# A change to a kernel

A Trainium2 kernel in raw Bass. Each change is traced through the code before it is run; then its result is given, and at the end why.

## The inputs

From the reference program:

~~~python
kernel_name = 'mk_perceiver_d1_seqx_r4_5efe26'
~~~

The reference program's inputs, by name, type and shape:

~~~text
x: float32 [1, 256, 512]
ctx_2048: float32 [1, 4096, 512]
mask_BxS2_bk0: bool [1, 4096]
L0_attn_w_qkv: float32 [512, 1536]
L0_attn_w_out: float32 [512, 512]
L0_attn_q_gain: float32 [16]
L0_ffn_gate_w: float32 [512, 64]
L0_ffn_gate_proj_w: float32 [64, 512, 192]
L0_ffn_up_proj_w: float32 [64, 512, 192]
L0_ffn_down_proj_w: float32 [64, 192, 512]
~~~

## The kernel

This version passes the check below. Parts that the changes do not touch are left out, as marked.

~~~python
import numpy as np
import concourse.bass as bass
from concourse import mybir
from contextlib import ExitStack
F32 = mybir.dt.float32
BF16 = mybir.dt.bfloat16
F32R = mybir.dt.float32r
I32 = mybir.dt.int32
U8 = mybir.dt.uint8
ALU = mybir.AluOpType
ACT = mybir.ActivationFunctionType
AX = mybir.AxisListType
P = 128
TOK, D = 256, 512
TH = TOK // P
DC = D // P
# ... lines 17 to 20 left out
HEADS, HD = 16, 32
HG = 4
EXP_N, TOPK, INTER = 64, 8, 192
TEAM = 4
TEAMS = EXP_N // TEAM
BLK = P // TEAM
RING = 4
LAPS = TEAMS // RING
EARLY = 3
FIXED = EARLY * TEAM
LATE = TEAMS - EARLY
AHEAD = 20000
MAIN_I = P
TAIL_I = INTER - MAIN_I
EPS_LN, EPS_UNIT = 1e-5, 1e-6
# ... lines 36 to 41 stand in the diff
    es = ExitStack()
    with es:
        def sb(name, shape, dt=F32):
            return es.enter_context(nc.sbuf_tensor(name, shape, dt))
        def sem(name):
            return es.enter_context(nc.semaphore(name))
        psum = es.enter_context(nc.psum_tensor("psum", [P, 8, 512], F32))
        bank = [psum[:, i, :] for i in range(8)]
        ident = sb("ident", [P, P])
        ident_b = sb("ident_b", [P, P], BF16)
        causal_b = sb("causal_b", [P, 3, P], BF16)
        order_row = sb("order_row", [EXP_N, EXP_N])
        order_col = sb("order_col", [EXP_N, 1])
        turn_row = sb("turn_row", [EXP_N, EXP_N])
        warm = sb("warm", [1, 1])
        side = sb("side", [P, 2])
        lane = sb("lane", [P, TEAM])
# ... lines 59 to 66 stand in the diff
        ones_f = sb("ones_f", [P, HD])
        later_b = sb("later_b", [P, TH, TOK], BF16)
        col_i = sb("col_i", [P, 1])
        row8 = sb("row8", [NG, NG])
        x_sb = sb("x_sb", [P, TH, D])
        xn = sb("xn", [P, TH, D])
        xnT = sb("xnT", [P, DC, TOK])
# ... lines 74 to 86 left out
        after = sb("after", [NG, 1])
        before = sb("before", [NG, 1])
        plan = sb("plan", [1, 16], I32)
        any_valid = sb("any_valid", [P, 1])
        GU_W = DC * INTER
        DOWN_AT = 2 * GU_W
        TAIL_AT = DOWN_AT + D
        SLOT_W = TAIL_AT + D // 2
        TEAM_W = TEAM * SLOT_W
        store = sb("store", [P, RING * TEAM_W + 7168])
        def carver(at, end):
            pos = [at]
            def carve(shape, dt=F32):
                n = int(np.prod(shape[1:])) * (4 if dt == F32 else 2) // 4
                assert pos[0] + n <= end, (pos, n, end)
                a = store[:, pos[0]:pos[0] + n]
                pos[0] += n
                if dt != F32:
                    a = a.bitcast(dt)
                names = "abcd"[:len(shape) - 1]
                if len(names) > 1:
                    a = a.rearrange(f"p ({' '.join(names)}) -> p {' '.join(names)}",
                                    **{k: v for k, v in zip(names[:-1], shape[1:])})
                return a
            return carve
        ring = [store[:, r * TEAM_W:(r + 1) * TEAM_W].rearrange("p (e n) -> p e n", e=TEAM) for r in range(RING)]
        LAST = EARLY * TEAM_W
        END = RING * TEAM_W + 7168
        carve = carver(LAST - TEAM_W, LAST)
# ... lines 116 to 118 left out
        carve = carver(LAST, END)
# ... lines 120 to 123 left out
        carve = carver(LAST + DC * 4 * D, END)
# ... lines 125 to 129 left out
        qkT = carve([P, HG, 2 * TOK])
        carve = carver(LAST, LAST + DC * 3 * D)
        s_probs = carve([P, 2, 4, 3 * P])
        s_probsT = carve([P, 3, 4, P])
        y_inv = carve([P, TOK])
        carve = carver(RING * TEAM_W, END)
        xparts = carve([P, TH, 3, DC, P], BF16)
        rest = carve([P, TH, DC, P])
# ... lines 138 to 141 left out
        size = carve([P, 1])
        turn = carve([P, EXP_N])
        chosen_b = carve([P, TH, EXP_N], BF16)
# ... lines 145 to 159 stand in the diff
        hid_twice = hid[:, P:].rearrange("p (r h) -> p r h", h=2)
        hidT = carve([P, 3, P])
        m_run = sb("m_run", [P, TH])
# ... lines 163 to 168 left out
        r_sum = sb("r_sum", [P, TH, 2])
        r_pair = sb("r_pair", [P, TH])
# ... lines 171 to 191 left out
        turns = sb("turns", [1, EXP_N], I32)
        cnt_i = sb("cnt_i", [1, TEAMS], I32)
        radix = sb("radix", [1, TEAMS])
        lane_radix = sb("lane_radix", [1, EXP_N])
# ... lines 196 to 202 stand in the diff
        s_gpc = sem("gpsimd_chain")
        s_dve = sem("dve_chain")
        s_dvl = sem("dve_loop_chain")
# ... lines 206 to 261 left out
        s_rw = sem("router_weights_ready")
# ... lines 263 to 266 left out
        s_tnp = sem("tables_in_turn_order_in_psum")
        s_tn = sem("tables_in_turn_order")
        s_warm = sem("silu_table_in")
        s_htt = sem("tails_of_hid_turned")
# ... lines 271 to 273 left out
        s_xp = sem("third_parts_ready")
        s_trn = sem("turn_table_ready")
        s_lst = sem("turn_lists_in_psum")
        s_cnt = sem("rounds_and_team_words_ready")
        s_pks = sem("packed_counts_ready")
        s_set = sem("presets_ready")
# ... lines 280 to 291 stand in the diff
        s_xg = sem("gathered_in_psum")
        s_xgc = sem("gathered_ready")
        s_w = [sem(f"weights_loaded_{r}") for r in range(RING)]
        s_gu = sem("gate_up_in_psum")
        s_si = sem("silu_ready")
        s_h = sem("hidden_ready")
        s_htp = sem("hiddenT_in_psum")
        s_ht = sem("hiddenT_ready")
        s_y = sem("expert_out_in_psum")
        s_ws = sem("slot_weight_ready")
        s_yh = sem("weighted_out_first_part")
        s_yl = sem("weighted_out_second_part")
# ... lines 304 to 309 left out
        class Chain:
            def __init__(self, eng, s, base=0):
                self.eng, self.s, self.base, self.n = eng, s, base, 0
            def step(self, ins, wait=True):
                self.n += 1
                ins.then_inc(self.s, 1)
                if wait:
                    self.wait()
            def wait(self):
# ... lines 319 to 321 left out
        def _(sp):
# ... lines 323 to 363 left out
            done = sp.alloc_register("sp_done")
            sp.reg_mov(done, 0)
            def reload(q, r):
                sp.reg_add(done, done, (sp.snap(left) & 7) + 1)
                sp.reg_mov(left, sp.snap(left) >> 3)
                team = team_of(word_of(q))
# ... lines 370 to 388 left out
        def rotate(eng, ch, h, src, dst, parts):
            cos = cs_sb[:, h, 0, :].unsqueeze(1).to_broadcast([P, HEADS // 2, HD // 2])
            sin = cs_sb[:, h, 1, :].unsqueeze(1).to_broadcast([P, HEADS // 2, HD // 2])
            pairs, out = (t.rearrange("p (a d) -> p a d", d=2 * HD) for t in (src, dst))
# ... lines 393 to 421 left out
        def _(pool):
# ... lines 423 to 430 left out
            pool.affine_select(out=later_b[:, :, :], in_=later_b[:, :, :], compare_op=ALU.is_gt, fill=0.0,
                               base=0, pattern=[[-P, TH], [1, TOK]], channel_multiplier=-1).then_inc(s_const, 1)
# ... lines 433 to 451 left out
            pairs = turn_row[:, FIXED:EXP_N - TEAM].rearrange("p (m k j) -> p m k j", k=2, j=TEAM)
# ... lines 453 to 457 left out
            pool.iota(slot_no[:, :, :], pattern=[[BLK, TOK // BLK], [1, BLK]], base=1, channel_multiplier=0,
                      allow_small_or_imprecise_dtypes=True).then_inc(s_tables, 1)
            pool.wait_ge(s_small, 32)
            for h in range(TH):
                pool.wait_ge(s_rawq, h + 1)
                if h:
                    pool.wait_ge(s_rotq, h)
                    ch.wait()
                rotate(pool, ch, h, qk_n[:, h, 0:D], qk_n[:, h, 0:D], rotq).then_inc(s_rotq, 1)
            pool.memset(place_T[:, :].bitcast(F32), 0.0).then_inc(s_mt, 1)
            pool.memset(y_parts[:, :, :].bitcast(F32), 0.0).then_inc(s_yl, 1)
            for q in range(TEAMS // 2):
                pool.memset(radix[:, q::TEAMS // 2], float(8 ** q)).then_inc(s_set, 1)
            for j in range(TEAM):
# ... lines 472 to 529 stand in the diff
            for h in range(TH):
                dve.memset(bank[4 + 2 * h], 0.0).then_inc(s_o, 1)
            ch.step(dve.memset(o_acc, 0.0), wait=False)
            ch.step(dve.memset(alpha[:, :], 0.0), wait=False)
            ch.step(dve.memset(l_run[:, :], 0.0), wait=False)
            ch.step(dve.memset(m_run[:, :], LOWEST), wait=False)
            dve.wait_ge(s_const, 4)
            ch.step(dve.tensor_copy(col_b[:, :], col_i[0:EXP_N, :]), wait=False)
            dve.wait_ge(s_mask, 16)
            dve.tensor_reduce(flag_b[:, :], mask_u8[:, :], AX.X, ALU.max).then_inc(s_flag, 1)
            dve.wait_ge(s_flag, 1)
            ch.step(dve.tensor_copy(flag[:, :], flag_b[:, :]), wait=False)
            ch.step(dve.tensor_scalar(bias8[:, :], mask_u8[:, :], 1.0, BIG, ALU.subtract, ALU.mult))
            dve.wait_ge(s_pos, 1)
            ch.step(dve.tensor_scalar(after[:, :], col_i[0:NG, :], bank[2][0:NG, 1:2], bank[2][0:NG, 0:1], ALU.add, ALU.subtract))
            ch.step(dve.tensor_scalar(before[:, :], bank[2][0:NG, 0:1], after[:, :], flag[:, :], ALU.subtract, ALU.mult))
            dve.tensor_scalar(pick_b[:, :], row8[:, :], after[:, :], before[:, :], ALU.subtract, ALU.is_equal).then_inc(s_pick, 1)
            ch.step(dve.tensor_scalar(pick[:, :], row8[:, :], after[:, :], before[:, :], ALU.subtract, ALU.is_equal), wait=False)
            ch.step(dve.tensor_scalar(any_valid[:, :], bank[2][:, 1:2], 1.0, None, ALU.min), wait=False)
            ch.step(dve.memset(plan[:, :], 0))
            half_n = plan[0:1, 15:16]
            ch.step(dve.tensor_scalar(half_n, bank[2][0:1, 1:2], 1.0, None, ALU.add))
# ... lines 552 to 560 left out
            for half in range(2):
                ch.step(dve.tensor_reduce(side[:, half:half + 1], ident[:, half::2], AX.X, ALU.add), wait=False)
            ch.step(dve.tensor_reduce(lane[:, :], ident[:, :].rearrange("p (e s) -> p e s", e=TEAM), AX.X, ALU.add), wait=False)
            for h in range(TH):
                ch.step(dve.tensor_scalar(tok_b[:, h:h + 1], col_i[:, :], float(h * P), None, ALU.add), wait=False)
            dve.wait_ge(s_plan, 1)
            n = dve.value_load(plan[0:1, 15:16], min_val=1, max_val=NG // 2)
            STEPS = 13
            with dve.Fori(0, n) as i:
                lc = Chain(dve, s_dvl, base=i * STEPS)
                for h in range(TH):
                    dve.wait_ge(s_o, 2 * i + h + 1)
                    dve.scalar_tensor_tensor(o_acc[:, h], o_acc[:, h], alpha[:, h:h + 1], bank[4 + 2 * h],
                                             ALU.mult, ALU.add).then_inc(s_oc, 1)
# ... lines 575 to 581 left out
                def first_max(h):
# ... lines 583 to 585 left out
                    lc.step(dve.tensor_tensor(m_low[:, hs], m_run[:, hs], m_grp[:, 0, hs], ALU.max), wait=False)
                def second_max(h):
# ... lines 588 to 591 left out
                    lc.step(dve.tensor_tensor(m_new[:, hs], m_low[:, hs], m_grp[:, 1, hs], ALU.max))
                    dve.tensor_tensor(m_diff[:, hs], m_run[:, hs], m_new[:, hs], ALU.subtract).then_inc(s_md, 1)
# ... lines 594 to 603 left out
                copy_probsT(1)
                dve.wait_ge(s_md, 2 * i + 2)
                lc.step(dve.tensor_copy(m_run[:, :], m_new[:, :]), wait=False)
                dve.wait_ge(s_al, 2 * i + 2)
                lc.step(dve.tensor_tensor(l_old[:, :], l_run[:, :], alpha[:, :], ALU.mult), wait=False)
                lc.step(dve.tensor_tensor(r_pair[:, :], r_sum[:, :, 0], r_sum[:, :, 1], ALU.add))
                lc.step(dve.tensor_tensor(l_run[:, :], l_old[:, :], r_pair[:, :], ALU.add))
                lc.step(dve.reciprocal(o_scale[:, :], l_run[:, :]))
                assert lc.n == STEPS, lc.n
            ch.step(dve.tensor_scalar(o_scale[:, :], o_scale[:, :], any_valid[:, :], None, ALU.mult))
            ch.step(dve.tensor_tensor(a_scale[:, :], alpha[:, :], o_scale[:, :], ALU.mult))
            for h in range(TH):
                ch.step(dve.scalar_tensor_tensor(x_sb[:, h], o_acc[:, h], a_scale[:, h:h + 1], x_sb[:, h],
                                                 ALU.mult, ALU.add), wait=False)
            ch.wait()
            for h in range(TH):
                dve.wait_ge(s_o, 2 * n + h + 1)
                dve.scalar_tensor_tensor(x_sb[:, h], bank[4 + 2 * h], o_scale[:, h:h + 1], x_sb[:, h],
                                         ALU.mult, ALU.add).then_inc(s_x1, 1)
# ... lines 623 to 627 left out
            for h in range(TH):
                dve.wait_ge(s_sq, 2 * h + 2)
                keys = qk_n[:, h, D:2 * D]
                ch.step(rotate(dve, ch, h, bank[3 * h + 1], keys, rotk), wait=False)
# ... lines 632 to 642 left out
                ch.step(dve.tensor_scalar(q_neg[:, h], head_r[:, h, 0:HEADS], -1.0, None, ALU.mult), wait=False)
# ... lines 644 to 657 left out
            for g in range(HG):
# ... lines 659 to 666 left out
                if g + 1 < HG:
                    dve.wait_ge(s_pv, g + 1)
                    ch.step(dve.reciprocal(y_inv, bank[1][:, TOK:2 * TOK]))
                    dve.tensor_tensor(xnT[:, g, :], bank[1][:, 0:TOK], y_inv, ALU.mult).then_inc(s_yn, 1)
            halves = [slice(h * P, (h + 1) * P) for h in range(TH)]
            for h, half in enumerate(halves):
                dve.wait_ge(s_den, h + 1)
                ch.step(dve.reciprocal(y_inv[:, half], bank[2 + h][:, half]), wait=False)
            for h, half in enumerate(halves):
                dve.wait_ge(s_pv, HG + h)
                ch.wait()
# ... lines 678 to 693 left out
            ch.step(dve.tensor_reduce(rsum[:, :], rexp, AX.X, ALU.add))
            ch.step(dve.reciprocal(rsum[:, :], rsum[:, :]))
            dve.tensor_tensor(rw, rexp, rsum[:, :].unsqueeze(2).to_broadcast([P, TH, EXP_N]), ALU.mult).then_inc(s_rw, 1)
# ... lines 697 to 699 left out
            ch.step(dve.tensor_scalar(size_key[0:EXP_N], n_col, float(EXP_N), order_col[:, :], ALU.mult, ALU.add), wait=False)
            ch.step(dve.scalar_tensor_tensor(size_keys[0:EXP_N], n_row, float(EXP_N), order_row[:, :], ALU.mult, ALU.add), wait=False)
            ch.step(dve.tensor_copy(size[0:EXP_N], n_col))
            ch.step(dve.tensor_scalar(larger[0:EXP_N], size_keys[0:EXP_N], size_key[0:EXP_N], None, ALU.is_gt))
            ch.step(dve.tensor_reduce(place[0:EXP_N], larger[0:EXP_N], AX.X, ALU.add))
            dve.tensor_scalar(turn[0:EXP_N], turn_row[:, :], place[0:EXP_N], None, ALU.is_equal).then_inc(s_trn, 1)
            dve.wait_ge(s_rank, 1)
            dve.scalar_tensor_tensor(rank, bank[2][:, 0:TH * EXP_N].rearrange("p (h e) -> p h e", h=TH), 1.0,
                                     chosen_b, ALU.add, ALU.mult).then_inc(s_rk, 1)
# ... lines 709 to 719 stand in the diff
            ch.step(dve.tensor_scalar(cnt_i[:, :], cnt_i[:, :], BLK.bit_length() - 1, None, ALU.arith_shift_right))
# ... lines 721 to 748 stand in the diff
                                      bank[0][:, INTER + MAIN_I:2 * INTER].unsqueeze(2).to_broadcast([P, TAIL_I, 2]),
                                      ALU.mult).then_inc(s_h, 1)
                    dve.wait_ge(s_htp, v + 1)
                    dve.tensor_copy(hidT[:, 0], bank[1][:, 0:P]).then_inc(s_ht, 1)
# ... lines 753 to 766 stand in the diff
            dve.wait_ge(s_mm, 1)
            dve.tensor_copy(x_sb[:, 0], bank[4]).then_inc(s_fin, 1)
        @block.scalar
        def _(act):
# ... lines 771 to 773 left out
            act.activation(half_of_xnT(0), chunks(5), ACT.Copy).then_inc(s_xna, 1)
            act.wait_ge(s_plan, 1)
            n = act.value_load(plan[0:1, 15:16], min_val=1, max_val=NG)
            with act.Fori(0, n) as i:
                def copy_ctxT(j):
                    for c in (0, 2):
                        act.wait_ge(s_t, 2 * DC * i + DC * j + c + 1)
                        act.activation(ctxT[:, j, c], bank[c], ACT.Copy).then_inc(s_ta, 1)
                def exps(h):
                    act.wait_ge(s_nb, 2 * i + h + 1)
                    for j in range(2):
                        act.activation(probs[:, h, j], bank[4 + 2 * h + j], ACT.Exp, bias=nbias[:, h:h + 1], scale=XSCALE,
                                       accum_out=r_sum[:, h, j:j + 1]).then_inc(s_p, 1)
# ... lines 787 to 789 left out
                def copy_probsT(h):
                    act.wait_ge(s_pt, 4 * i + 2 * h + 1)
                    act.activation(probsT[:, h, 0], bank[2 * h].rearrange("p (k t) -> p k t", k=KC), ACT.Copy).then_inc(s_pta, 1)
# ... lines 793 to 801 left out
            act.activation(half_of_xnT(0), chunks(5), ACT.Copy).then_inc(s_xna, 1)
            for h in range(TH):
                act.wait_ge(s_qkv, 2 * h + 1)
                act.activation(qk_n[:, h, 0:D], bank[3 * h], ACT.Copy).then_inc(s_rawq, 1)
# ... lines 806 to 827 left out
            for g in range(HG):
                if g:
                    act.wait_ge(s_pv, g)
                for j in range(2):
                    act.wait_ge(s_spt, 3 * g + j + 1)
                    act.activation(s_probsT[:, j], bank[PT_BANKS[j]].rearrange("p (r t) -> p r t", r=4), ACT.Copy).then_inc(s_spa, 1)
# ... lines 834 to 836 left out
            def first_parts(h):
                act.wait_ge(s_xn, 2 * TH + h + 1)
                act.activation(xparts[:, h, 0], xn[:, h].rearrange("p (q c) -> p c q", c=DC), ACT.Copy).then_inc(s_xp1, 1)
            def second_parts(h):
                act.wait_ge(s_xr1, h + 1)
                act.activation(xparts[:, h, 1], rest[:, h], ACT.Copy).then_inc(s_xp2, 1)
            def copy_xnT(h):
                act.wait_ge(s_xnt, 2 * TH + h + 1)
                act.activation(half_of_xnT(h), chunks(6 + h), ACT.Copy).then_inc(s_xna, 1)
            first_parts(0)
            copy_xnT(0)
            act.activation(x_sb[:, 0], bank[4], ACT.Copy).then_inc(s_x2, 1)
# ... lines 849 to 855 left out
            def copy_gathered():
                act.activation(xs, bank[3].rearrange("p (c s) -> p c s", c=DC), ACT.Copy).then_inc(s_xgc, 1)
            act.wait_ge(s_flp, 2)
# ... lines 859 to 864 stand in the diff
            act.activation(warm[:, :], ntop[0:1, 0:1], ACT.Silu).then_inc(s_warm, 1)
            def rounds_of(q):
                count = act.value_load(rounds[0:1, bass.ds(q, 1)], min_val=1, max_val=TOK // BLK)
                with act.Fori(0, count):
# ... lines 869 to 884 stand in the diff
        @block.tensor
        def _(pe):
# ... lines 887 to 896 left out
            n = pe.value_load(plan[0:1, 15:16], min_val=1, max_val=NG // 2)
            pe.wait_ge(s_xna, 1)
            with pe.Fori(0, n) as i:
# ... lines 900 to 1009 left out
            for g in range(HG):
# ... lines 1011 to 1035 left out
                if g + 1 < HG:
                    weigh(bank[1], values, first_rows + second_rows)
                    weigh(bank[1][:, TOK:], ones, first_rows + second_rows).then_inc(s_pv, 1)
# ... lines 1039 to 1050 left out
                last.then_inc(s_op, 1)
            def keep_clock(b, times):
                for _ in range(times):
# ... lines 1054 to 1071 stand in the diff
                    if stop:
                        last.then_inc(s_mm, 1)
            pe.wait_ge(s_ch, 2)
            for dst, left, right in ((bank[3][0:EXP_N, EXP_N:2 * EXP_N], lambda h: ones_b[:, 0:EXP_N], lambda h: chosen_b[:, h]),
                                     (bank[3][0:EXP_N, 0:1], lambda h: chosen_b[:, h], lambda h: ones_b[:, 0:1])):
                for h in range(TH):
                    last = pe.matmul(dst, left(h), right(h), start=(h == 0), stop=(h == TH - 1))
# ... lines 1079 to 1088 left out
            def gather(chosen_slots):
                for c in range(DC):
                    for k, (part, h) in enumerate((part, h) for part in range(3) for h in range(TH)):
                        last = pe.matmul(bank[3][:, c * P:(c + 1) * P],
                                         xparts[:, h, part, c, :], chosen_slots[:, h * P:(h + 1) * P], start=(k == 0), stop=(k == 3 * TH - 1))
                last.then_inc(s_xg, 1)
            pe.wait_ge(s_rw, 1)
            flip(0)
            pe.wait_ge(s_trn, 1)
            pe.matmul(bank[1][0:1, 0:EXP_N], col_i[0:EXP_N, :], turn[0:EXP_N], start=True, stop=True)
            pe.matmul(bank[1][0:1, EXP_N:2 * EXP_N], size[0:EXP_N], turn[0:EXP_N], start=True, stop=True).then_inc(s_lst, 1)
            pe.wait_ge(s_rk, 1)
            flip(1)
            pe.wait_ge(s_xp, 2)
            pe.wait_ge(s_pk, 1)
            gather(picks)
            def row_numbers(slot):
                for h in range(TH):
                    last = pe.matmul(bank[7][:, 0:1], picks[:, bass.ds(slot * TOK + h * P, P)], tok_b[:, h:h + 1],
# ... lines 1108 to 1186 stand in the diff
            pe.wait_ge(s_yl, pe.snap(step) + 1)
            mix(1, stop=True)
_INS = ['x', 'ctx_2048', 'mask_BxS2_bk0', 'L0_attn_w_qkv', 'L0_attn_w_out', 'L0_attn_q_gain', 'L0_ffn_gate_w',
        'L0_ffn_gate_proj_w', 'L0_ffn_up_proj_w', 'L0_ffn_down_proj_w']
def kernel(**inputs):
# ... lines 1192 to 1197 left out
    for name in _INS:
        a = _np.ascontiguousarray(inputs[name])
        arrays[f"in_{name}_dram"] = a
        args.append(nc.dram_tensor(f"in_{name}_dram", a.shape, _mybir.dt.from_np(a.dtype), kind="ExternalInput").ap())
# ... lines 1202 to 1204 left out
    args.append(nc.dram_tensor("rope_dram", (TOK, 2, HD // 2), _mybir.dt.float32, kind="ExternalInput").ap())
    args.append(nc.dram_tensor("out_0_dram", (1, TOK, D), _mybir.dt.float32, kind="ExternalOutput").ap())
# ... lines 1207 to 1209 left out
~~~

## The check

Each version is built for the chip and then run in the instruction-level simulator with its race detector on. The run must end, and the outputs must be finite and agree with the reference within bounds. A version can fail by a data race, a semaphore race, a deadlock, NaN or inf, wrong values, a read of memory that it has not written, or a refusal by the build. The simulator fills memory that was never written with NaN and refuses most reads of bytes that still belong to an earlier tile. The race detector takes semaphore waits and drains, with what follows from them, as order. Queue order serves between TensorE's matmuls and transposes, except in the row-tile case below; on another engine it does not order a compute instruction's write after an earlier compute instruction's read, whatever the distance. It also counts as data races, when nothing orders them, two engines on one PSUM bank and 32-partition quadrant, reads included; two matmuls from different row tiles of one tiling mode into one bank and quadrant; and two Pool instructions in which different Q7 cores both read or both write the same 16 partitions, the cores being counted from each operand's start partition. A wait on an engine's compute instruction covers its earlier compute instructions. Most reads of SBUF or PSUM bytes last written under another tensor's name are refused, padding included.

## Change 1, to the kernel above

~~~diff
--- before.py
+++ after.py
@@ -36,6 +36,7 @@
 XSCALE = float(1.0 / np.sqrt(np.float32(D)))
 BIG = 1e30
 PICKS = 4
+SPILL = 5
 LOWEST = -3.0e38
 def perceiver(nc, x, ctxm, mask, w_qkv, w_out, q_gain, gate_w, gate_proj, up_proj, down_proj,
               rope_cs, out):
@@ -59,8 +60,9 @@
         zero = sb("zero", [P, 1])
         ready = sb("ready", [P, 1])
         tok_b = sb("tok_b", [P, TH], BF16)
-        row_no = sb("row_no", [P, 1], I32)
+        row_no = sb("row_no", [P, 2], I32)
         least = sb("least", [1, TEAMS])
+        total = sb("total", [1, 1], I32)
         x_dram = nc.dram_tensor("x_normed_rows", (TOK, D), F32)
         slot_no = sb("slot_no", [P, TOK // BLK, BLK])
         ones_b = sb("ones_b", [P, P], BF16)
@@ -145,15 +147,15 @@
         rexp = carve([P, TH, EXP_N])
         rw_rank = carve([P, 2, TH, EXP_N])
         rw, rank = rw_rank[:, 0], rw_rank[:, 1]
-        turned = carve([P, 2, TH, EXP_N])
+        turned = carve([P, 2, TH, EXP_N + SPILL * TEAM])
         flipped = carve([P, 2, TH, P])
         picks = carve([P, PICKS * TOK], BF16)
         apart = carve([P, TH, TEAM, BLK])
         w_rest = carve([P, TH, EXP_N])
-        w_early = carve([P, TH, 3, FIXED], BF16)
-        w_late = carve([P, TH, 3, EXP_N], BF16)
+        w_parts = carve([P, TH, 3, EXP_N], BF16)
         w_lanes = carve([P, 3, TEAM])
-        x_rows = carve([P, D])
+        landing = rest.rearrange("p h c q -> p (h c q)")
+        x_rows = store[:, RING * TEAM_W:RING * TEAM_W + D]
         xs = carve([P, DC, P])
         silu = carve([P, INTER])
         hid = carve([P, 2 * P])
@@ -196,7 +198,7 @@
         spare = sb("spare", [1, EXP_N])
         packs = sb("packs", [1, 2], I32)
         team_word = sb("team_word", [1, TEAMS], I32)
-        rounds = sb("rounds", [1, TEAMS], I32)
+        rounds = sb("rounds", [1, TEAMS + SPILL], I32)
         s_x = sem("x_loaded")
         s_mask = sem("mask_loaded")
         s_const = sem("constants_ready")
@@ -280,12 +282,14 @@
         s_rk = sem("rank_table_ready")
         s_ap = sem("rank_less_slot_ready")
         s_pk = sem("pick_written")
-        s_pk1 = sem("second_pick_written")
         s_idp = sem("row_numbers_in_psum")
         s_idx = sem("row_numbers_ready")
+        s_rdy = sem("row_numbers_seen")
+        s_des = sem("row_numbers_taken")
         s_xd = sem("normed_rows_stored")
-        s_rdy = sem("row_numbers_seen")
-        s_gat = sem("rows_gathered")
+        s_gat = [sem("rows_gathered_even"), sem("rows_gathered_odd")]
+        s_land = sem("rows_landed")
+        s_row = sem("rows_moved")
         s_wp = sem("weight_parts_ready")
         s_mtp = sem("place_and_weights_in_psum")
         s_mt = sem("place_ready")
@@ -472,58 +476,72 @@
                 pool.memset(lane_radix[:, j::TEAM], float(EXP_N ** j)).then_inc(s_set, 1)
             pool.memset(least[:, 0:1], float(BLK)).then_inc(s_set, 1)
             pool.memset(least[:, 1:], 0.0).then_inc(s_set, 1)
+            pool.memset(rounds[:, TEAMS:], 1).then_inc(s_set, 1)
             ch.step(pool.memset(zero[:, :], 0.0))
+            pool.memset(ready[:, :], 0.0).then_inc(s_row, 2)
             for h in range(TH):
                 pool.wait_ge(s_xp1, h + 1)
                 pool.tensor_tensor(rest[:, h], xn[:, h].rearrange("p (q c) -> p c q", c=DC),
                                    xparts[:, h, 0], ALU.subtract).then_inc(s_xr1, 1)
                 pool.wait_ge(s_xp2, h + 1)
                 pool.tensor_tensor(xparts[:, h, 2], rest[:, h], xparts[:, h, 1], ALU.subtract).then_inc(s_xp, 1)
-            def weight_parts(src, dst, columns):
-                part = w_rest[:, :, 0:columns]
-                zeros = zero[:, :].unsqueeze(2).to_broadcast([P, TH, columns])
-                ch.step(pool.tensor_tensor(dst[:, :, 0], src, zeros, ALU.subtract))
-                ch.step(pool.tensor_tensor(part, src, dst[:, :, 0], ALU.subtract))
-                ch.step(pool.tensor_tensor(dst[:, :, 1], part, zeros, ALU.subtract))
-                pool.tensor_tensor(dst[:, :, 2], part, dst[:, :, 1], ALU.subtract).then_inc(s_wp, 1)
+            ch.step(pool.memset(turned[:, :, :, EXP_N:], 0.0))
+            def fetch(u, b):
+                pool.tensor_tensor(ready[:, :], zero[:, :], zero[:, :], ALU.subtract).then_inc(s_rdy, 1)
+                pool.indirect_dma_start(landing[:, b * D:(b + 1) * D], None, x_dram[:, :],
+                                        bass.IndirectOffsetOnAxis(ap=row_no[:, b:b + 1], axis=0), engine_sem=s_des).then_inc(s_gat[b], 16)
+            pool.wait_ge(s_xp, 2)
+            pool.wait_ge(s_xd, 32)
+            pool.wait_ge(s_idx, 1)
+            fetch(1, 1)
             pool.wait_ge(s_tables, 11)
-            pool.wait_ge(s_rw, 1)
-            weight_parts(rw[:, :, 0:FIXED], w_early, FIXED)
-            pool.wait_ge(s_xd, 32)
-            pool.wait_ge(s_rk, 1)
             pool.wait_ge(s_cnt, 1)
-            step = pool.alloc_register("pool_step")
-            pool.reg_mov(step, 1)
-            def differences(ranks, slots):
-                return pool.tensor_tensor(apart, ranks.unsqueeze(3).to_broadcast([P, TH, TEAM, BLK]),
-                                          slots.unsqueeze(1).to_broadcast([P, TH, TEAM, BLK]), ALU.subtract).then_inc(s_ap, 1)
-            def fetch_rows(u):
-                pool.wait_ge(s_idx, u)
-                pool.wait_ge(s_xg, u)
-                pool.tensor_tensor(ready[:, :], zero[:, :], zero[:, :], ALU.subtract).then_inc(s_rdy, 1)
-                pool.indirect_dma_start(x_rows, None, x_dram[:, :], bass.IndirectOffsetOnAxis(ap=row_no[:, :], axis=0)).then_inc(s_gat, 16)
-            def rounds_of(q, ranks, first=0):
+            team, part = pool.alloc_register("pool_team"), pool.alloc_register("pool_part")
+            pool.reg_mov(team, 0)
+            pool.reg_mov(part, 1)
+            wrap = pool.alloc_register("pool_wrap")
+            def next_round():
+                q, r = pool.snap(team, min_val=0, max_val=TEAMS + SPILL - 1), pool.snap(part, min_val=0, max_val=TOK // BLK - 1)
                 count = pool.value_load(rounds[0:1, bass.ds(q, 1)], min_val=1, max_val=TOK // BLK)
-                with pool.Fori(first, count) as r:
-                    u = pool.snap(step)
-                    pool.wait_ge(s_pk, u)
-                    differences(ranks[:, :, bass.ds(q * TEAM, TEAM)], slot_no[:, bass.ds(r, 1), :])
-                    fetch_rows(u)
-                    pool.reg_add(step, step, 1)
-            rounds_of(0, rank, first=1)
-            with pool.Fori(1, EARLY) as q:
-                rounds_of(q, rank)
+                pool.reg_mov(wrap, (r + (TOK // BLK + 1) - count) >> 3)
+                w = pool.snap(wrap, min_val=0, max_val=1)
+                pool.reg_add(team, team, w)
+                pool.reg_mov(part, (r + 1) & (7 - w * 7))
+            def differences(u):
+                q = pool.snap(team, min_val=0, max_val=TEAMS + SPILL - 1)
+                r = pool.snap(part, min_val=0, max_val=TOK // BLK - 1)
+                pool.wait_ge(s_pk, u)
+                ranks = turned[:, 1, :, bass.ds(q * TEAM, TEAM)]
+                pool.tensor_tensor(apart, ranks.unsqueeze(3).to_broadcast([P, TH, TEAM, BLK]),
+                                   slot_no[:, bass.ds(r, 1), :].unsqueeze(1).to_broadcast([P, TH, TEAM, BLK]),
+                                   ALU.subtract).then_inc(s_ap, 1)
+            next_round()
             pool.wait_ge(s_tn, 1)
-            weight_parts(turned[:, 0], w_late, EXP_N)
-            with pool.Fori(EARLY, TEAMS) as q:
-                rounds_of(q, turned[:, 1])
-            final = turned[:, 1, :, EXP_N - TEAM:], slot_no[:, 0:1, :]
-            u = pool.snap(step)
-            pool.wait_ge(s_pk, u)
-            differences(*final)
-            fetch_rows(u)
-            pool.wait_ge(s_pk, u + 1)
-            differences(*final)
+            differences(2)
+            next_round()
+            differences(3)
+            part1 = w_rest
+            zeros = zero[:, :].unsqueeze(2).to_broadcast([P, TH, EXP_N])
+            weights = turned[:, 0, :, 0:EXP_N]
+            ch.step(pool.tensor_tensor(w_parts[:, :, 0], weights, zeros, ALU.subtract))
+            ch.step(pool.tensor_tensor(part1, weights, w_parts[:, :, 0], ALU.subtract))
+            ch.step(pool.tensor_tensor(w_parts[:, :, 1], part1, zeros, ALU.subtract))
+            pool.tensor_tensor(w_parts[:, :, 2], part1, w_parts[:, :, 1], ALU.subtract).then_inc(s_wp, 1)
+            n = pool.value_load(total[0:1, 0:1], min_val=TEAMS + 1, max_val=TEAMS * TOK // BLK)
+            pairs = pool.alloc_register("pool_pairs")
+            pool.reg_mov(pairs, (n + 1) >> 1)
+            with pool.Fori(0, pool.snap(pairs, min_val=1, max_val=TEAMS * TOK // BLK)) as i:
+                for b in range(2):
+                    u = i * 2 + (2 + b)
+                    pool.wait_ge(s_idx, u)
+                    pool.wait_ge(s_row, u)
+                    fetch(u, b)
+                    pool.wait_ge(s_gat[1 - b], i * 16 + 16)
+                    pool.tensor_tensor(ready[:, :], zero[:, :], zero[:, :], ALU.subtract).then_inc(s_land, 1)
+                    next_round()
+                    differences(u + 2)
+            pool.wait_ge(s_gat[1], pool.snap(pairs) * 16 + 16)
+            pool.tensor_tensor(ready[:, :], zero[:, :], zero[:, :], ALU.subtract).then_inc(s_land, 1)
         @block.vector
         def _(dve):
             ch = Chain(dve, s_dve)
@@ -709,11 +727,11 @@
             dve.wait_ge(s_rk, 1)
             def pick_of(slot):
                 return picks[:, slot * TOK:(slot + 1) * TOK].rearrange("p (h e s) -> p h e s", h=TH, e=TEAM)
-            for u, done in ((0, s_pk), (1, s_pk1)):
+            for u in range(2):
                 dve.tensor_tensor(pick_of(u), rank[:, :, 0:TEAM].unsqueeze(3).to_broadcast([P, TH, TEAM, BLK]),
-                                  slot_no[:, u:u + 1, :].unsqueeze(1).to_broadcast([P, TH, TEAM, BLK]), ALU.is_equal).then_inc(done, 1)
+                                  slot_no[:, u:u + 1, :].unsqueeze(1).to_broadcast([P, TH, TEAM, BLK]), ALU.is_equal).then_inc(s_pk, 1)
             dve.wait_ge(s_lst, 1)
-            dve.wait_ge(s_set, TEAMS // 2 + TEAM + 2)
+            dve.wait_ge(s_set, TEAMS // 2 + TEAM + 3)
             lists = bank[1][0:1, 0:2 * EXP_N]
             ch.step(dve.tensor_reduce(cnt_i[:, :], lists[:, EXP_N:].rearrange("p (q e) -> p q e", e=TEAM), AX.X, ALU.max))
             ch.step(dve.scalar_tensor_tensor(cnt_i[:, :], cnt_i[:, :], -1.0, least[:, :], ALU.add, ALU.max))
@@ -721,28 +739,31 @@
             ch.step(dve.tensor_tensor(spare[:, 0:TEAMS], cnt_i[:, :], radix[:, :], ALU.mult))
             with nc.allow_low_precision(reason="whole numbers below 2**24"):
                 dve.tensor_reduce(packs[:, :], spare[:, 0:TEAMS].rearrange("p (w q) -> p w q", w=2), AX.X, ALU.add).then_inc(s_pks, 1)
-                dve.tensor_scalar(rounds[:, :], cnt_i[:, :], 1.0, None, ALU.add).then_inc(s_cnt, 1)
+                ch.step(dve.tensor_scalar(rounds[:, 0:TEAMS], cnt_i[:, :], 1.0, None, ALU.add))
+                dve.tensor_reduce(total[:, :], rounds[:, 0:TEAMS], AX.X, ALU.add).then_inc(s_cnt, 1)
                 dve.wait_ge(s_pks, 1)
                 ch.step(dve.tensor_tensor(spare[:, :], lists[:, 0:EXP_N], lane_radix[:, :], ALU.mult))
                 dve.tensor_reduce(team_word[:, :], spare[:, :].rearrange("p (q e) -> p q e", e=TEAM), AX.X, ALU.add).then_inc(s_cnt, 1)
-            def write_pick(slot):
+            def write_pick(slot, u):
+                dve.wait_ge(s_ap, u - 1)
                 dve.tensor_scalar(picks[:, bass.ds(slot * TOK, TOK)], apart.rearrange("p h e s -> p (h e s)"), 0.0, None,
                                   ALU.is_equal).then_inc(s_pk, 1)
-            def write_rows():
-                dve.tensor_copy(row_no[:, :], bank[7][:, 0:1]).then_inc(s_idx, 1)
-            dve.wait_ge(s_idp, 1)
-            write_rows()
+            def write_rows(column, u):
+                dve.wait_ge(s_idp, u)
+                dve.tensor_copy(row_no[:, bass.ds(column, 1)], bank[7][:, 0:1]).then_inc(s_idx, 1)
+            write_rows(1, 1)
             dve.wait_ge(s_cnt, 1)
-            dve.wait_ge(s_ap, 1)
-            write_pick(1)
+            write_pick(2, 2)
+            write_pick(3, 3)
+            write_rows(0, 2)
             step = dve.alloc_register("dve_step")
             dve.reg_mov(step, 0)
             with dve.Fori(0, TEAMS) as q:
                 count = dve.value_load(rounds[0:1, bass.ds(q, 1)], min_val=1, max_val=TOK // BLK)
                 with dve.Fori(0, count):
                     v = dve.snap(step)
-                    dve.wait_ge(s_ap, v + 2)
-                    write_pick((v + 2) & (PICKS - 1))
+                    dve.wait_ge(s_des, v + 1)
+                    write_rows((v + 1) & 1, v + 3)
                     dve.wait_ge(s_si, v + 1)
                     dve.tensor_tensor(hid[:, 0:MAIN_I], silu[:, 0:MAIN_I], bank[0][:, INTER:INTER + MAIN_I], ALU.mult)
                     dve.tensor_tensor(hid_twice, silu[:, MAIN_I:].unsqueeze(2).to_broadcast([P, TAIL_I, 2]),
@@ -753,14 +774,13 @@
                     for half in range(2):
                         last = dve.tensor_scalar(hidT[:, 1 + half], bank[1][:, P:2 * P], side[:, half:half + 1], None, ALU.mult)
                     last.then_inc(s_htt, 1)
-                    dve.wait_ge(s_idp, v + 2)
-                    write_rows()
                     dve.wait_ge(s_mtp, v + 1)
                     lc = Chain(dve, s_dvw, base=v)
                     lc.step(dve.tensor_tensor(w_lanes, bank[2][:, TOK:TOK + 3 * TEAM].rearrange("p (n e) -> p n e", n=3),
                                               lane[:, :].unsqueeze(1).to_broadcast([P, 3, TEAM]), ALU.mult))
                     dve.tensor_reduce(w_slot[:, :], w_lanes.rearrange("p n e -> p (n e)"), AX.X, ALU.add).then_inc(s_ws, 1)
                     dve.tensor_scalar(place_T[:, :], bank[2][:, 0:TOK], 0.0, None, ALU.not_equal).then_inc(s_mt, 1)
+                    write_pick(v & (PICKS - 1), v + 4)
                     dve.wait_ge(s_yh, v + 1)
                     dve.scalar_tensor_tensor(y_parts[:, 1], bank[6], w_slot[:, :], y_parts[:, 0], ALU.mult, ALU.subtract).then_inc(s_yl, 1)
                     dve.reg_add(step, step, 1)
@@ -859,6 +879,8 @@
             act.activation(flipped[0:EXP_N], bank[7][0:EXP_N, :].rearrange("p (a h t) -> p a h t", a=2, h=TH), ACT.Copy).then_inc(s_flc, 1)
             act.wait_ge(s_xg, 1)
             copy_gathered()
+            act.wait_ge(s_tnp, 1)
+            act.activation(turned[:, :, :, 0:EXP_N], bank[6][:, 0:4 * EXP_N].rearrange("p (a h e) -> p a h e", a=2, h=TH), ACT.Copy).then_inc(s_tn, 1)
             act.wait_ge(s_cnt, 1)
             step = act.alloc_register("act_step")
             act.reg_mov(step, 0)
@@ -869,16 +891,15 @@
                     v = act.snap(step)
                     act.wait_ge(s_gu, v + 1)
                     act.activation(silu, bank[0][:, 0:INTER], ACT.Silu).then_inc(s_si, 1)
+                    act.wait_ge(s_land, v + 1)
+                    act.activation(x_rows, landing[:, bass.ds(((v + 1) & 1) * D, D)], ACT.Copy).then_inc(s_row, 1)
                     act.wait_ge(s_xg, v + 2)
                     copy_gathered()
                     act.wait_ge(s_y, v + 1)
                     act.wait_ge(s_ws, v + 1)
                     act.activation(y_parts[:, 0], bank[6], ACT.Copy, scale=w_slot[:, :]).then_inc(s_yh, 1)
                     act.reg_add(step, step, 1)
-            rounds_of(0)
-            act.wait_ge(s_tnp, 1)
-            act.activation(turned, bank[7][:, 0:4 * EXP_N].rearrange("p (a h e) -> p a h e", a=2, h=TH), ACT.Copy).then_inc(s_tn, 1)
-            with act.Fori(1, TEAMS) as q:
+            with act.Fori(0, TEAMS) as q:
                 rounds_of(q)
             act.wait_ge(s_mm, 2)
             act.activation(x_sb[:, 1], bank[5], ACT.Copy).then_inc(s_fin2, 1)
@@ -1054,18 +1075,19 @@
                     pe.matmul(bank[b], later_b[:, 0, 0:P], later_b.rearrange("p h t -> p (h t)"), start=True, stop=True)
             pe.wait_ge(s_gw, 16)
             for h in range(TH):
+                keep_clock(3, 3)
                 pe.wait_ge(s_xn, 2 * TH + h + 1)
                 transpose_half(pe, 6 + h, h)
+                keep_clock(3, 3)
                 pe.wait_ge(s_xna, TH + h + 1)
                 for c in range(DC):
                     last = pe.matmul(bank[h][:, 0:EXP_N], xnT[:, c, h * P:(h + 1) * P], gate_sb[:, c, :],
                                      start=(c == 0), stop=(c == DC - 1))
                 last.then_inc(s_lg, 1)
-                if h == 0:
-                    keep_clock(3, 4)
             pe.wait_ge(s_x2, 2)
             for h in range(TH):
                 residual(h)
+            keep_clock(3, 3)
             def mix(part, stop=False):
                 for h in range(TH):
                     last = pe.matmul(bank[4 + h], place_T[:, h * P:(h + 1) * P], y_parts[:, part], start=False, stop=stop)
@@ -1108,79 +1130,81 @@
                                      start=(h == 0), stop=(h == TH - 1))
                 last.then_inc(s_idp, 1)
             pe.wait_ge(s_flc, 1)
-            pe.wait_ge(s_pk1, 1)
+            pe.wait_ge(s_pk, 2)
             row_numbers(1)
-            pe.wait_ge(s_wp, 1)
+            for a in range(2):
+                for h in range(TH):
+                    at = (a * TH + h) * EXP_N
+                    last = pe.matmul(bank[6][:, at:at + EXP_N], flipped[0:EXP_N, a, h], turn[0:EXP_N], start=True, stop=True)
+            last.then_inc(s_tnp, 1)
             pe.wait_ge(s_pks, 1)
             def counts_word(w):
                 return pe.value_load(packs[0:1, w:w + 1], min_val=0, max_val=8 ** (TEAMS // 2) - 1)
-            packed = [counts_word(0)]
+            packed = [counts_word(0), counts_word(1)]
             team_count = pe.alloc_register("pe_team_count")
             step = pe.alloc_register("pe_step")
             pe.reg_mov(step, 0)
-            def team_rounds(q, r, loads):
+            def team_rounds(q, r, loads, first=0):
                 word, at = divmod(q, TEAMS // 2)
                 pe.reg_mov(team_count, ((packed[word] >> (3 * at)) & 7) + 1)
                 count = pe.snap(team_count, min_val=1, max_val=TOK // BLK)
                 pe.wait_ge(s_w[r], 16 * 4 * TEAM * loads)
-                with pe.Fori(0, count):
-                    v = pe.snap(step)
-                    pe.wait_ge(s_xgc, v + 1)
-                    for c in range(DC):
-                        for e in range(TEAM):
-                            quarter = slice(e * BLK, (e + 1) * BLK)
-                            w = ring[r][:, e, 0:DOWN_AT].rearrange("p (g c n) -> p g c n", g=2, c=DC)
-                            last = pe.matmul(bank[0][quarter, 0:2 * INTER], xs[:, c, quarter], w[:, :, c, :],
-                                             start=(c == 0), stop=(c == DC - 1))
-                    last.then_inc(s_gu, 1)
-                    pe.wait_ge(s_yl, v + 1)
-                    pe.wait_ge(s_mt, v + 1)
-                    mix(0)
-                    mix(1)
-                    weights = w_early[:, :, :, q * TEAM:(q + 1) * TEAM] if q < EARLY else w_late[:, :, :, q * TEAM:(q + 1) * TEAM]
-                    pe.wait_ge(s_pk, v + 1)
-                    for h in range(TH):
-                        pe.matmul(bank[2][:, h * P:(h + 1) * P], picks[:, bass.ds((v & (PICKS - 1)) * TOK + h * P, P)], ident_b[:, :],
-                                  start=True, stop=True)
-                    for h in range(TH):
-                        last = pe.matmul(bank[2][:, TOK:TOK + 3 * TEAM], picks[:, bass.ds((v & (PICKS - 1)) * TOK + h * P, P)],
-                                         weights[:, h], start=(h == 0), stop=(h == TH - 1))
-                    last.then_inc(s_mtp, 1)
-                    pe.wait_ge(s_h, v + 1)
-                    for k in range(2):
-                        last = pe.transpose(bank[1][:, k * P:(k + 1) * P], hid[:, k * P:(k + 1) * P], ident[:, :])
-                    last.then_inc(s_htp, 1)
-                    pe.wait_ge(s_gat, (v + 1) * 16)
-                    for c in range(DC):
-                        last = pe.transpose(bank[3][:, c * P:(c + 1) * P], x_rows[:, bass.ds((v & 1) * 0 + c, P, step=DC)], ident[:, :])
-                    last.then_inc(s_xg, 1)
-                    pe.wait_ge(s_pk, v + 3)
-                    pe.wait_ge(s_idx, v + 1)
-                    if q == 1:
-                        pe.wait_ge(s_tn, 1)
-                    row_numbers((v + 2) & (PICKS - 1))
-                    pe.wait_ge(s_ht, v + 1)
-                    for k, (cols, at) in enumerate(((slice(0, D), DOWN_AT), (slice(0, D // 2), TAIL_AT), (slice(D // 2, D), TAIL_AT))):
-                        if k == 1:
-                            pe.wait_ge(s_htt, v + 1)
-                        for e in range(TEAM):
-                            quarter = slice(e * BLK, (e + 1) * BLK)
-                            last = pe.matmul(bank[6][quarter, cols], hidT[:, k, quarter],
-                                             ring[r][:, e, at:at + cols.stop - cols.start], start=(k == 0), stop=(k == 2))
-                    last.then_inc(s_y, 1)
+                with pe.Fori(first, count):
+                    one_round(q, r, pe.snap(step))
                     pe.reg_add(step, step, 1)
-            team_rounds(0, 0, 1)
-            packed.append(counts_word(1))
-            pe.wait_ge(s_idx, pe.snap(step) + 1)
-            for a in range(2):
+            def one_round(q, r, v, first=False):
+                pe.wait_ge(s_xgc, v + 1)
+                for c in range(DC):
+                    for e in range(TEAM):
+                        quarter = slice(e * BLK, (e + 1) * BLK)
+                        w = ring[r][:, e, 0:DOWN_AT].rearrange("p (g c n) -> p g c n", g=2, c=DC)
+                        last = pe.matmul(bank[0][quarter, 0:2 * INTER], xs[:, c, quarter], w[:, :, c, :],
+                                         start=(c == 0), stop=(c == DC - 1))
+                last.then_inc(s_gu, 1)
+                if first:
+                    pe.wait_ge(s_pk, 3)
+                    pe.wait_ge(s_idx, 1)
+                    row_numbers(2)
+                pe.wait_ge(s_pk, v + 4)
+                pe.wait_ge(s_idx, v + 2)
+                row_numbers((v + 3) & (PICKS - 1))
+                pe.wait_ge(s_yl, v + 1)
+                pe.wait_ge(s_mt, v + 1)
+                mix(0)
+                mix(1)
+                pe.wait_ge(s_h, v + 1)
+                for k in range(2):
+                    last = pe.transpose(bank[1][:, k * P:(k + 1) * P], hid[:, k * P:(k + 1) * P], ident[:, :])
+                last.then_inc(s_htp, 1)
+                if first:
+                    pe.wait_ge(s_wp, 1)
+                    pe.wait_ge(s_tn, 1)
+                slot = (v & (PICKS - 1)) * TOK
                 for h in range(TH):
-                    at = (a * TH + h) * EXP_N
-                    last = pe.matmul(bank[7][:, at:at + EXP_N], flipped[0:EXP_N, a, h], turn[0:EXP_N], start=True, stop=True)
-            last.then_inc(s_tnp, 1)
-            for q in range(1, TEAMS):
-                if q == EARLY:
-                    pe.wait_ge(s_wp, 2)
-                team_rounds(q, q % RING, q // RING + 1)
+                    pe.matmul(bank[2][:, h * P:(h + 1) * P], picks[:, bass.ds(slot + h * P, P)], ident_b[:, :],
+                              start=True, stop=True)
+                for h in range(TH):
+                    last = pe.matmul(bank[2][:, TOK:TOK + 3 * TEAM], picks[:, bass.ds(slot + h * P, P)],
+                                     w_parts[:, h, :, q * TEAM:(q + 1) * TEAM], start=(h == 0), stop=(h == TH - 1))
+                last.then_inc(s_mtp, 1)
+                pe.wait_ge(s_ht, v + 1)
+                for k, (cols, at) in enumerate(((slice(0, D), DOWN_AT), (slice(0, D // 2), TAIL_AT), (slice(D // 2, D), TAIL_AT))):
+                    if k == 1:
+                        pe.wait_ge(s_row, v + 3)
+                        for c in range(DC):
+                            last = pe.transpose(bank[3][:, c * P:(c + 1) * P], x_rows[:, c::DC], ident[:, :])
+                        last.then_inc(s_xg, 1)
+                        pe.wait_ge(s_htt, v + 1)
+                    for e in range(TEAM):
+                        quarter = slice(e * BLK, (e + 1) * BLK)
+                        last = pe.matmul(bank[6][quarter, cols], hidT[:, k, quarter],
+                                         ring[r][:, e, at:at + cols.stop - cols.start], start=(k == 0), stop=(k == 2))
+                last.then_inc(s_y, 1)
+            pe.wait_ge(s_w[0], 16 * 4 * TEAM)
+            one_round(0, 0, 0, first=True)
+            pe.reg_add(step, step, 1)
+            for q in range(TEAMS):
+                team_rounds(q, q % RING, q // RING + 1, first=int(q == 0))
             pe.wait_ge(s_yh, pe.snap(step))
             pe.wait_ge(s_mt, pe.snap(step) + 1)
             mix(0)
~~~

### Trace

**1. Hunks in order.**
- `SPILL = 5`; `row_no` becomes [P, 2]; `total` is new.
- Carves: `turned` is widened to 84 columns; `w_parts` replaces `w_early`/`w_late`; `landing` views `rest`; `x_rows` is `store[:, RING*TEAM_W : +512]`, the head of `xparts`.
- `rounds` is [1, 21]; `s_pk1` goes; `s_des`, `s_gat[0..1]`, `s_land`, `s_row` are new.
- Pool: new memsets, `fetch`, `next_round`, `differences(u)`, a loop over pairs of rounds.
- DVE: both first picks on `s_pk`; `s_set` threshold +1; `total`; picks 2, 3 ahead; `write_rows` alternates columns behind `s_des`.
- ACT: the `turned` copy moves early and reads bank 6; new `landing` to `x_rows` copy.
- PE: extra `keep_clock(3, 3)`; the turn matmuls move early into bank 6; `one_round` is reordered, round 0 peeled.

**2. Space.** Fp32 words per partition: `turned` +80, `w_parts` 192 against 36+192 (−36), carved `x_rows` −512. The carve shrinks by 468.

**3. `s_set`.** Increments: 8 radix + 4 lane + 2 `least` + 1 `rounds` tail = 15, and `TEAMS // 2 + TEAM + 3` = 15. Exact.

**4. `s_pk`, `s_ap`.** All `s_pk` increments come from DVE: picks 0, 1 give 2, picks 2, 3 give 4, round v gives v+5. `differences(u)` waits `s_pk >= u`, which is pick u−1, the last reader of `apart`; it raises `s_ap` to u−1, the value `write_pick(slot, u)` waits for. With N = `total`, DVE's last pick is N+3 and needs `s_ap >= N+2`. Pool's last u is 2·pairs+1, giving `differences(2·pairs+3)`.
- N even: `differences(N+3)`, `s_ap` = N+2. Met exactly.
- N odd: `differences(N+4)` waits `s_pk >= N+4`; DVE reaches (N−1)+5 = N+4. Met.

**5. Odd N, the other loop waits.** Last u = N+2.
- `s_idx >= N+2`: DVE's round N−1 does `write_rows(.., N+2)`, after PE's `row_numbers` of round N−1 takes `s_idp` to N+2. Met.
- `s_row >= N+2`: 2 from the memset plus N ACT copies. Met.
- ACT round v needs `s_land >= v+1`, posted at u = v+2 after `s_idx >= v+2`, written in DVE round v−1. No cycle appears.

**6. Spill indices.** Pool points at round u+2, at most N+4, which is team 16+4 = 20 < 21; columns 80..83 lie inside 84. In `next_round`, `(r + 9 - count) >> 3` is 1 exactly when r = count−1. `least[0] = 32` makes team 0's count at least 2, so the start at `part = 1` is valid. The tail of `turned` is set by a waited `ch.step` memset.

**7. `landing` and `s_gat`.** Fetch u goes to slot u&1. `fetch(1, 1)` takes `s_gat[1]` to 16. At i=0, b=0 waits `s_gat[1] >= 16` and b=1 waits `s_gat[0] >= 16`; at i=1, b=0 waits `s_gat[1] >= 32`, met by fetch 3. Each semaphore has one DMA in flight. Fetch u overwrites the slot of fetch u−2, copied in ACT round u−3, which brings `s_row` to u; `pool.wait_ge(s_row, u)` closes that. The last read of `rest` is covered by `pool.wait_ge(s_xp, 2)`.

**8. `x_rows` over `xparts`.** `gather(picks)` increments `s_xg` to 1, and ACT waits for it before any copy. ACT's copy in round v follows `s_gu >= v+1`, which comes after PE's round v−1 transposes, and a wait covers earlier instructions of that engine. PE's transposes wait `s_row >= v+3`, the copy of round v. Both directions are ordered.

**9. Does DVE overwrite a `row_no` column while a gather still reads it?** Round v writes column (v+1)&1 with rows v+3; the previous reader is fetch v+1.
- The explicit line is `dve.wait_ge(s_des, v + 1)`, fed by `engine_sem=s_des`. The Trainium skill does not say what this argument signals. Its DMA Bandwidth & Descriptors page says, of a kernel's ordering tools, that the completion semaphore is the one an author has.
- By completion, v ≥ 2: DVE round v−1 waits `s_yh >= v`, ACT round v−1 waited `s_land >= v`, which Pool posts after fetch v has completed. That covers fetch v only, not fetch v+1.
- Other chains into the head of DVE round v: `s_idp >= v+3` comes from PE round v, after `s_xgc >= v+1`, after round v−1's `s_xg`, again `s_land >= v`. Fetch v+1 is not covered.
- Round 0: the write of column 1 against `fetch(1, 1)` has only `s_des >= 1`.

So this write-after-read hangs on `s_des` alone. In the old code the order ran through completion: `s_gat`, PE, `s_idp`, `write_rows`. The name "row_numbers_taken" points to a signal that the indices were consumed, but the printed lines cannot confirm it. This stays open.

**10. Bank 7.** `row_numbers(1)` follows `s_flc`. In the first round `row_numbers(2)` waits `s_idx >= 1` and `row_numbers(3)` waits `s_idx >= 2`; later rounds wait `s_idx >= v+2`, DVE's copy of the previous numbers. DVE's copy waits `s_idp >= u`. ACT no longer reads bank 7 after the `flipped` copy.

**11. Bank 6.** The turn matmuls follow `s_flc`; the earlier ACT reads of bank 6 (`copy_xnT`) precede the `flipped` copy on ACT, so the wait covers them. ACT's `turned` copy is finished before round 0's down matmuls through `pe.wait_ge(s_tn, 1)`. Later rounds wait `s_yl >= v+1`. The group in bank 6 stays open across the bank 3 transposes, whose first-matmul clears touch only bank 3.

**12. Banks 0, 1, 2, 3 in the loop.**
- Bank 3 transposes in round v follow `s_xgc >= v+1`, the copy of the previous contents.
- Bank 2 writes follow `s_mt >= v+1`, posted by DVE's last bank 2 read of round v−1.
- Bank 1: DVE reads `lists` up to `team_word`. PE's round 0 transposes wait `s_h >= 1`, a later DVE instruction, which covers it.
- Bank 0: PE waited `s_h` in the previous round, and ACT's silu precedes that through `s_si`.

**13. `picks` reuse.** Round v's `write_pick(v & 3, v + 4)` overwrites pick v. Its PE readers are the bank 2 matmuls of round v and an earlier `row_numbers` (for pick 0, `gather(picks)`); DVE waited `s_mtp >= v+1` just before. Pick v is ready for PE through `s_pk >= v+4`.

**14. `s_cnt` and `total`.** The first increment now sits on the `total` reduce, after the chained write of `rounds`. Pool waits `s_cnt >= 1` before reading both. `counts_word(1)` follows `s_pks`.

**15. `ready` on Pool.** The writes carry no read of `ready`; the question is write after write. Within a loop step the `s_land` write follows the `s_rdy` write with only a wait on `s_gat[1 - b]` between, which concerns the previous DMA. Both have identical operands from partition 0, so each Q7 core writes its own 16 partitions; the check's Pool rule concerns different cores. The check names write after read as what queue order fails to give. A residual doubt remains.

**16. `keep_clock(3, 3)`.** PE now writes bank 3 before `s_xn`. The last ACT or DVE reader of bank 3 before this point is DVE's `reciprocal` of `bank[2 + h]` at h = 1; what PE waits for after it is in lines left out. The third call precedes the count matmuls on PE itself, each group opened with `start`.

**17. Weighing.** Counts close for even and odd N, so no deadlock is expected; rounds, picks and weights in turn order line up, since `turned` now serves all teams. No fault follows for certain from the printed lines. The open risks, all data races, rank: the `row_no` overwrite of step 9, the early bank 3 writes of step 16, the `ready` writes of step 15. The riskiest new access is DVE's `write_rows((v + 1) & 1, v + 3)`, and the line that closes it is `dve.wait_ge(s_des, v + 1)`, whose count matches fetch v+1 exactly. The forecast is a pass, with a data race as the likeliest alternative.

Verdict before the run: it passes the check (chance of passing: 62 in 100).

### Result

The version failed with a data race.

~~~text
RaceCondition: Single-core race (core 0)
WRITE(row_no) without proper synchronization with prior op READ(row_no) that updates rows_gathered_odd to 16, but this WRITE only waited on rows_gathered_odd >= 0.
Prior Instruction I-1544 :  PL DMACopy out=[dt.float32@store_set+38912:[[44032, 128], [1, 512]]] in=[dt.float32@x_normed_rows_set:[[512, 256], [1, 512]], dt.int32@row_no_set+1:[[2, 128], [1, 1]], R[Pool_last_index_1542]] queue=qPoolDynamic mode=Copy oob_is_err=True cce_op=AluOpType.bypass single_packet=False ant_dge_precooked=False  update:S[rows_gathered_odd]+=16 update:S[row_numbers_taken]++1
Current Instruction I-2433 : DVE TensorCopy out=[dt.int32@row_no_set:R[DVE_tmp_2438][[2, 128], [1, 1]]] in=[dt.float32@psum_set+3584:[[4096, 128], [1, 1]]]  update:S[row_numbers_ready]++1
~~~

## Trying a fix

Step 9 found it: I-2433 is `write_rows((v + 1) & 1, v + 3)`, and I-1544, the fetch on `rows_gathered_odd`, still reads `row_no`. `row_numbers_taken` does not order that read. The write needs the fetch's completion, which `s_land` at v + 1 already carries.

~~~diff
--- before.py
+++ after.py
@@ -763,5 +763,5 @@
                 with dve.Fori(0, count):
                     v = dve.snap(step)
-                    dve.wait_ge(s_des, v + 1)
+                    dve.wait_ge(s_land, v + 1)
                     write_rows((v + 1) & 1, v + 3)
                     dve.wait_ge(s_si, v + 1)
~~~

Pool raises `s_land` to v + 1 only after its completion wait for fetch v + 1, so the column's last reader is finished. That increment needs `s_idx` and `s_row` at v + 2; round v - 1, or the prologue and the memset, supply both. Pool posts at least N + 1, so the last round is served. No cycle appears. The remaining risk is a second fault later in the loop, where the first run never arrived; a pass is likelier. Chance of passing: 82 in 100.

The patched version failed with a data race.

~~~text
RaceCondition: Single-core race (core 0)
WRITE(ready) without proper synchronization with prior op WRITE(ready) which is Pool instruction #71, but this WRITE is only synchronized with Pool instructions through #69.
Prior Instruction I-1700 :  PL TensorTensor wait:S[rows_moved]>=R[Pool_tmp_1696] out=[dt.float32@ready_set:[[1, 128], [1, 1]]] in=[dt.float32@zero_set:[[1, 128], [1, 1]], dt.float32@zero_set:[[1, 128], [1, 1]]] op=AluOpType.subtract  update:S[row_numbers_seen]++1
Current Instruction I-1709 :  PL TensorTensor wait:S[rows_gathered_odd]>=R[Pool_tmp_1706] out=[dt.float32@ready_set:[[1, 128], [1, 1]]] in=[dt.float32@zero_set:[[1, 128], [1, 1]], dt.float32@zero_set:[[1, 128], [1, 1]]] op=AluOpType.subtract  update:S[rows_landed]++1
~~~

### A second try, on top of the first

The first fault is no longer reported: a second fault, which step 15 suspected, shows. I-1700, Pool instruction #71, is the `ready` write in `fetch(u, b)`; I-1709 is the write that posts `s_land`. The wait on `rows_gathered_odd` between them concerns the previous fetch, so Pool is covered only through #69. The change set this off by giving both signals one destination. A repair can make the second write wait for the first: fetch u brings `s_rdy` to u. The write after the loop has the same slip: it follows the last `s_land` write with only a fetch awaited, and the loop leaves `s_land` at 2·pairs. The next fetch is covered already: `s_row >= u + 1` follows ACT's wait for `s_land >= u - 1`, the post of step u.

~~~diff
--- before.py
+++ after.py
@@ -537,8 +537,10 @@
                     pool.wait_ge(s_row, u)
                     fetch(u, b)
+                    pool.wait_ge(s_rdy, u)
                     pool.wait_ge(s_gat[1 - b], i * 16 + 16)
                     pool.tensor_tensor(ready[:, :], zero[:, :], zero[:, :], ALU.subtract).then_inc(s_land, 1)
                     next_round()
                     differences(u + 2)
+            pool.wait_ge(s_land, pool.snap(pairs) * 2)
             pool.wait_ge(s_gat[1], pool.snap(pairs) * 16 + 16)
             pool.tensor_tensor(ready[:, :], zero[:, :], zero[:, :], ALU.subtract).then_inc(s_land, 1)
~~~

Both new waits are for Pool's own earlier instructions, so they add no cycle. `fetch(1, 1)` brings `s_rdy` to 1 and each later fetch adds 1, which matches u; the loop posts `s_land` twice per pair. Every pair of consecutive `ready` writes is then ordered by a wait. The remaining risk is another hidden race in the later rounds, which neither run reached, or in the left-out lines; a pass is likelier. Chance of passing: 80 in 100.

The patched version passed the check.

The run confirms that both races are gone; the patched version was not run on a chip. Completion orders the `row_no` overwrite, and two waits order the `ready` writes: a cure. Both `ready` writes store the same zero and no printed line reads `ready`, so the two waits added last change no result; they give the check the order that it asks for. Round v's hidden product now also waits for fetch v+1; by the printed counts the wait and `write_rows` could sit lower, before `s_mtp`. "with only a fetch awaited" is false: `differences` also waits for `s_pk`, which reaches back only to `s_land >= u - 2`. No run tested the post-loop wait alone.

## Why change 1 failed

By the first message, a gather's read of its indices is finished, for the check, at its completion semaphore; the `s_des` increment does not count. Before the change, `write_rows()` followed `s_idp >= v + 2`, posted after `pe.wait_ge(s_gat, (v + 1) * 16)`.

By the second, Pool's queue does not, for the check, order two writes of the same bytes. Before, each round wrote `ready` once, after `s_idx >= u`; DVE posted that after `s_ap >= u`, from a Pool instruction later than the previous `ready` write.

Harm on a chip from the first pair is unsettled (not run): the Trainium skill, DMA: Bandwidth & Descriptors, gives the completion semaphore as an author's means of ordering.

The trace in hindsight. Step 9 found the first pair and left it open. Step 17 then closed it: "the line that closes it is `dve.wait_ge(s_des, v + 1)`, whose count matches fetch v+1 exactly". It assumed that a matching count makes an order, resting on the name "row_numbers_taken". Step 9 had shown that no chain from the completion semaphore reaches the write, and had cited the page that names completion as the ordering tool. That called for a forecast of a race.

Step 15 located the second pair and saw that the wait between "concerns the previous DMA". It then leaned on each core writing its own partitions, and on the check naming write after read as what queue order fails to give. The first reason answers only the rule on different Q7 cores; the second makes an order out of silence. The check lists waits and drains as order and lets queue order serve on TensorE, so an unawaited second write was a race to forecast, not a "residual doubt".

The counts of steps 2 to 7 hold on recount. The bank 3 writes of step 16 stand unchanged in the patched version, which passed, so they are no race for the check.

To carry over. When a change reuses an indirect DMA's index column sooner, follow the overwrite back to a wait on that DMA's completion semaphore at its full count. A wait on the `engine_sem` signal with the right count was not accepted as order here. When it adds a second write to the same bytes on Pool, find the wait that covers the first write: queue order was not accepted there either.
